# Scratch placement for the output-projection weight sums inside the score ring of a fused post-norm decoder layer

A Trainium2 kernel in raw Bass, reviewed for correctness before it was run.

## The reference

~~~python
import numpy as np
import jax
import jax.numpy as jnp
def _softmax(x, axis=-1):
    return jax.nn.softmax(x, axis=axis)
def _gelu(x):
    return jax.nn.gelu(x, approximate=True)
def _silu(x):
    return jax.nn.silu(x)
def _sigmoid(x):
    return jax.nn.sigmoid(x)
def _layernorm(x, axis=-1, eps=1e-05):
    m = jnp.mean(x, axis=axis, keepdims=True)
    v = jnp.var(x, axis=axis, keepdims=True)
    return (x - m) / jnp.sqrt(v + eps)
def _scatter_add(tgt, idx, src, axis=0):
    return tgt.at[idx].add(src)
def _segment_sum(src, seg, n):
    return jax.ops.segment_sum(src, seg, n)
kernel_name = 'mk_decoder_postln_d1_seqx_r8_bb6aeb'
def setup_inputs(seed: int=0):
    np.random.seed(seed)
    _w = jnp.asarray
    def _rec_inputs():
        import jax
        import jax.numpy as jnp
        _rk = jax.random.key(seed)
        x = -0.0003929 + 0.9999 * jax.random.normal(jax.random.fold_in(_rk, 1), (2, 256, 512), jnp.float32)
        _lenS = 256 - jax.random.randint(jax.random.fold_in(_rk, 7), (2,), 0, max(1, 256 // 4) + 1, jnp.int32)
        _lenS2 = 512 - jax.random.randint(jax.random.fold_in(_rk, 8), (2,), 0, max(1, 512 // 4) + 1, jnp.int32)
        _ctx_1024P = jax.random.normal(jax.random.fold_in(_rk, 11), (2, 16, 128), jnp.float32)
        _ctx_1024c = jax.random.dirichlet(jax.random.fold_in(_rk, 511), 0.3 * jnp.ones((16,), jnp.float32), (2, 512))
        _ctx_1024t = jnp.einsum('bsk,bkd->bsd', _ctx_1024c, _ctx_1024P)
        _ctx_1024t = _ctx_1024t * jax.lax.rsqrt(jnp.mean(jnp.square(_ctx_1024t)) + 1e-12) * 0.953939
        ctx_1024 = -1.39393e-06 + 0.999914 * (_ctx_1024t + 0.3 * jax.random.normal(jax.random.fold_in(_rk, 611), (2, 512, 128), jnp.float32))
        _validS = jnp.arange(256)[None, :] < _lenS[:, None]
        _validS2 = jnp.arange(512)[None, :] < _lenS2[:, None]
        _causal = jnp.tril(jnp.ones((256, 256), dtype=bool))
        mask_SxS2_ff0 = jnp.where(jnp.ones((256, 512), dtype=bool), 0.0, -1000000000.0).astype(jnp.float32)
        return (x, ctx_1024, mask_SxS2_ff0)
    x, ctx_1024, mask_SxS2_ff0 = _rec_inputs()
    def _L0_attn_setup():
        import jax, jax.numpy as jnp
        import numpy as np
        HIDDEN = 512
        N_HEADS = 32
        N_KV_HEADS = 8
        HEAD_DIM = HIDDEN // N_HEADS
        N_REP = N_HEADS // N_KV_HEADS
        KV_DIM = N_KV_HEADS * HEAD_DIM
        def _kaiming_uniform(key, out_f, in_f):
            bound = 1.0 / np.sqrt(in_f)
            return jax.random.uniform(key, (out_f, in_f), jnp.float32, -bound, bound)
        def bitnet_linear(x, weight, scale_param):
            s = jnp.maximum(jnp.mean(jnp.abs(weight), axis=1), 1e-08)
            binary_w = jnp.sign(weight / s[:, None])
            y = jnp.einsum('bsi,oi->bso', x, binary_w)
            y = y * (s * scale_param)[None, None, :]
            return jnp.nan_to_num(y, nan=0.0, posinf=1000000.0, neginf=-1000000.0)
        key = jax.random.key(seed)
        ks = jax.random.split(key, 5)
        return {'hidden_states': jax.random.normal(ks[0], (1, 256, HIDDEN), jnp.float32), 'q_weight': _kaiming_uniform(ks[1], HIDDEN, HIDDEN), 'q_scale': jnp.ones((HIDDEN,), jnp.float32), 'k_weight': _kaiming_uniform(ks[2], KV_DIM, HIDDEN), 'k_scale': jnp.ones((KV_DIM,), jnp.float32), 'v_weight': _kaiming_uniform(ks[3], KV_DIM, HIDDEN), 'v_scale': jnp.ones((KV_DIM,), jnp.float32), 'o_weight': _kaiming_uniform(ks[4], HIDDEN, HIDDEN), 'o_scale': jnp.ones((HIDDEN,), jnp.float32)}
    _L0_attn_all = _L0_attn_setup()
    _L0_attn_in = {k: v for k, v in _L0_attn_all.items() if k in ('q_weight', 'q_scale', 'k_weight', 'k_scale', 'v_weight', 'v_scale', 'o_weight', 'o_scale')}
    del _L0_attn_all
    def _L0_xattn_setup():
        import math
        import jax, jax.numpy as jnp
        import numpy as np
        N_HEADS = 32
        N_KV_HEADS = 8
        N_REP = N_HEADS // N_KV_HEADS
        HEAD_DIM = 512 // N_HEADS
        key = jax.random.key(seed)
        kq, kk, kv = jax.random.split(key, 3)
        B, S, T = (2, 256, 256)
        q = jax.random.normal(kq, (B, S, N_HEADS * HEAD_DIM), dtype=jnp.float32)
        k = jax.random.normal(kk, (B, T, N_KV_HEADS * HEAD_DIM), dtype=jnp.float32)
        v = jax.random.normal(kv, (B, T, N_KV_HEADS * HEAD_DIM), dtype=jnp.float32)
        mask = jnp.zeros((S, T), dtype=jnp.float32)
        return {'q': q, 'k': k, 'v': v, 'start_pos': 0, 'mask': mask}
    _L0_xattn_all = _L0_xattn_setup()
    _L0_xattn_in = {k: v for k, v in _L0_xattn_all.items() if k in ()}
    del _L0_xattn_all
    def _L0_ffn_setup():
        import jax, jax.numpy as jnp
        import numpy as np
        B_L, B_H = (4, 8)
        LIN_SLOPE, LIN_INTER, EST_T = (1.0, 0.0, 64.0)
        BATCH, SEQ, IN_F, OUT_F = (4, 256, 512, 512)
        MAX_BITS = 8
        def dequant_kbit(qweight, lut, bit):
            O, I32 = (qweight.shape[1], qweight.shape[2])
            shifts = jnp.arange(32, dtype=jnp.int32)
            idx = jnp.zeros((O, I32 * 32), dtype=jnp.int32)
            for p in range(bit):
                bits = (qweight[p][:, :, None] >> shifts & 1).reshape(O, I32 * 32)
                idx = idx | bits << p
            return jnp.take_along_axis(lut, idx, axis=1)
        key = jax.random.key(seed)
        k = jax.random.split(key, 5)
        x = jax.random.normal(k[0], (BATCH, SEQ, IN_F), dtype=jnp.float32)
        qweight = jax.random.randint(k[1], (MAX_BITS, OUT_F, IN_F // 32), 0, 2147483647, dtype=jnp.int32)
        lut4 = jax.random.normal(k[2], (OUT_F, 2 ** B_L), dtype=jnp.float32) * 0.02
        lut8 = jax.random.normal(k[3], (OUT_F, 2 ** B_H), dtype=jnp.float32) * 0.02
        bias = jax.random.normal(k[4], (OUT_F,), dtype=jnp.float32) * 0.01
        return {'x': x, 'qweight': qweight, 'lut4': lut4, 'lut8': lut8, 'bias': bias}
    _L0_ffn_all = _L0_ffn_setup()
    _L0_ffn_in = {k: v for k, v in _L0_ffn_all.items() if k in ('qweight', 'lut4', 'lut8', 'bias')}
    del _L0_ffn_all
    return {'x': x, 'ctx_1024': ctx_1024, 'mask_SxS2_ff0': mask_SxS2_ff0, 'L0_attn_q_weight': _L0_attn_in['q_weight'], 'L0_attn_q_scale': _L0_attn_in['q_scale'], 'L0_attn_k_weight': _L0_attn_in['k_weight'], 'L0_attn_k_scale': _L0_attn_in['k_scale'], 'L0_attn_v_weight': _L0_attn_in['v_weight'], 'L0_attn_v_scale': _L0_attn_in['v_scale'], 'L0_attn_o_weight': _L0_attn_in['o_weight'], 'L0_attn_o_scale': _L0_attn_in['o_scale'], 'L0_ffn_qweight': _L0_ffn_in['qweight'], 'L0_ffn_lut4': _L0_ffn_in['lut4'], 'L0_ffn_lut8': _L0_ffn_in['lut8'], 'L0_ffn_bias': _L0_ffn_in['bias']}
def reference(x, ctx_1024, mask_SxS2_ff0, L0_attn_q_weight, L0_attn_q_scale, L0_attn_k_weight, L0_attn_k_scale, L0_attn_v_weight, L0_attn_v_scale, L0_attn_o_weight, L0_attn_o_scale, L0_ffn_qweight, L0_ffn_lut4, L0_ffn_lut8, L0_ffn_bias):
    import jax
    import jax.numpy as jnp
    def _L0_attn_ref(hidden_states, q_weight, q_scale, k_weight, k_scale, v_weight, v_scale, o_weight, o_scale):
        import jax, jax.numpy as jnp
        import numpy as np
        HIDDEN = 512
        N_HEADS = 32
        N_KV_HEADS = 8
        HEAD_DIM = HIDDEN // N_HEADS
        N_REP = N_HEADS // N_KV_HEADS
        KV_DIM = N_KV_HEADS * HEAD_DIM
        def _kaiming_uniform(key, out_f, in_f):
            bound = 1.0 / np.sqrt(in_f)
            return jax.random.uniform(key, (out_f, in_f), jnp.float32, -bound, bound)
        def bitnet_linear(x, weight, scale_param):
            s = jnp.maximum(jnp.mean(jnp.abs(weight), axis=1), 1e-08)
            binary_w = jnp.sign(weight / s[:, None])
            y = jnp.einsum('bsi,oi->bso', x, binary_w)
            y = y * (s * scale_param)[None, None, :]
            return jnp.nan_to_num(y, nan=0.0, posinf=1000000.0, neginf=-1000000.0)
        b, s, _ = hidden_states.shape
        q = bitnet_linear(hidden_states, q_weight, q_scale)
        k = bitnet_linear(hidden_states, k_weight, k_scale)
        v = bitnet_linear(hidden_states, v_weight, v_scale)
        q = q.reshape(b, s, N_HEADS, HEAD_DIM).transpose(0, 2, 1, 3)
        k = k.reshape(b, s, N_KV_HEADS, HEAD_DIM).transpose(0, 2, 1, 3)
        v = v.reshape(b, s, N_KV_HEADS, HEAD_DIM).transpose(0, 2, 1, 3)
        k = jnp.repeat(k, N_REP, axis=1)
        v = jnp.repeat(v, N_REP, axis=1)
        scores = jnp.einsum('bhqd,bhkd->bhqk', q, k) / np.sqrt(HEAD_DIM)
        attn = jax.nn.softmax(scores, axis=-1)
        out = jnp.einsum('bhqk,bhkd->bhqd', attn, v)
        out = out.transpose(0, 2, 1, 3).reshape(b, s, HIDDEN)
        return bitnet_linear(out, o_weight, o_scale)
    def _L0_xattn_ref(q, k, v, start_pos, mask):
        import math
        import jax, jax.numpy as jnp
        import numpy as np
        N_HEADS = 32
        N_KV_HEADS = 8
        N_REP = N_HEADS // N_KV_HEADS
        HEAD_DIM = 512 // N_HEADS
        b, s, _ = q.shape
        t = k.shape[1]
        xq = q.reshape(b, s, N_KV_HEADS, N_REP, HEAD_DIM)
        xk = k.reshape(b, t, N_KV_HEADS, HEAD_DIM)
        xv = v.reshape(b, t, N_KV_HEADS, HEAD_DIM)
        scores = jnp.einsum('bsgrd,btgd->bgrst', xq, xk) / math.sqrt(HEAD_DIM)
        scores = scores + mask
        probs = jax.nn.softmax(scores.astype(jnp.float32), axis=-1).astype(q.dtype)
        out = jnp.einsum('bgrst,btgd->bsgrd', probs, xv)
        return out.reshape(b, s, N_HEADS * HEAD_DIM)
    def _L0_ffn_ref(x, qweight, lut4, lut8, bias):
        import jax, jax.numpy as jnp
        import numpy as np
        B_L, B_H = (4, 8)
        LIN_SLOPE, LIN_INTER, EST_T = (1.0, 0.0, 64.0)
        BATCH, SEQ, IN_F, OUT_F = (4, 256, 512, 512)
        MAX_BITS = 8
        def dequant_kbit(qweight, lut, bit):
            O, I32 = (qweight.shape[1], qweight.shape[2])
            shifts = jnp.arange(32, dtype=jnp.int32)
            idx = jnp.zeros((O, I32 * 32), dtype=jnp.int32)
            for p in range(bit):
                bits = (qweight[p][:, :, None] >> shifts & 1).reshape(O, I32 * 32)
                idx = idx | bits << p
            return jnp.take_along_axis(lut, idx, axis=1)
        e = jnp.linalg.norm(x, axis=-1) * LIN_SLOPE + LIN_INTER
        mask = e > EST_T
        w_l = dequant_kbit(qweight, lut4, B_L)
        w_h = dequant_kbit(qweight, lut8, B_H)
        y_l = jnp.einsum('bsi,oi->bso', x, w_l)
        y_h = jnp.einsum('bsi,oi->bso', x, w_h)
        y = jnp.where(mask[..., None], y_h, y_l) + bias
        return y
    x = _layernorm(x + _L0_attn_ref(x, L0_attn_q_weight, L0_attn_q_scale, L0_attn_k_weight, L0_attn_k_scale, L0_attn_v_weight, L0_attn_v_scale, L0_attn_o_weight, L0_attn_o_scale), axis=-1)
    x = _layernorm(x + _L0_xattn_ref(x, ctx_1024, ctx_1024, 0, mask_SxS2_ff0), axis=-1)
    x = _layernorm(x + _L0_ffn_ref(x, L0_ffn_qweight, L0_ffn_lut4, L0_ffn_lut8, L0_ffn_bias), axis=-1)
    return x
_drawn_inputs = setup_inputs
def setup_inputs(seed=0):
    import zlib
    import numpy as np
    out = dict(_drawn_inputs(seed))
    spreads = {'mask_SxS2_ff0': (0.0, 0.8),
     'L0_attn_q_scale': (1.0, 0.6),
     'L0_attn_k_scale': (1.0, 0.6),
     'L0_attn_v_scale': (1.0, 0.6),
     'L0_attn_o_scale': (1.0, 0.6)}
    factors = {'L0_attn_q_weight': 8.0,
     'L0_attn_k_weight': 7.203,
     'L0_attn_v_weight': 3.505,
     'L0_attn_o_weight': 3.456,
     'L0_ffn_bias': 6.304}
    for name, (base, spread) in spreads.items():
        noise = np.random.default_rng([zlib.crc32(name.encode()), seed]).standard_normal(out[name].shape)
        drawn = base * np.exp(spread * noise) if base else spread * noise
        out[name] = jnp.asarray(drawn.astype(out[name].dtype))
    for name, factor in factors.items():
        out[name] = (out[name] * factor).astype(out[name].dtype)
    return out
~~~

## The kernel before

This version failed with a data race:

~~~text
RaceCondition: Single-core race (core 0)
WRITE(SM) without proper synchronization with prior op READ(SM) which is Pool instruction #30, but this WRITE is only synchronized with Pool instructions through #28.
Prior Instruction I-198 :  PL TensorTensor out=[dt.float32@SM_set+6144:[[12288, 128], [1, 1024]]] in=[dt.float32@SM_set+6144:[[12288, 128], [1, 1024]], dt.bfloat16@SM_set:[[24576, 128], [1, 1024]]] op=AluOpType.subtract  update:S[pool_own]++1
Current Instruction I-1827 : DVE TensorReduce wait:S[ld_wo]>=16 out=[dt.float32@SM_set+256:[[12288, 128], [512, 2], [1, 256]]] in=[dt.float32@SM_set+4096:[[12288, 128], [1, 512], [512, 4]]] op=AluOpType.add axis=AxisListType.X apply_absolute_value=True  update:S[abs_ready]++1
~~~

Parts that the change does not touch are left out, as marked.

~~~python
from contextlib import ExitStack
import concourse.bass as bass
from concourse import mybir
F32 = mybir.dt.float32
BF16 = mybir.dt.bfloat16
I32 = mybir.dt.int32
U8 = mybir.dt.uint8
ALU = mybir.AluOpType
ACT = mybir.ActivationFunctionType
AX = mybir.AxisListType
P = 128
B, S, D = 2, 256, 512
T2 = 512
H, G, HD = 32, 8, 16
R = H // G
N = B * S
NT = N // P
DT = D // P
QT = S // P
KV = G * HD
VW = 32
Q_PART = (0, 0, 1, 1, 0, 2)
K_PART = (0, 1, 0, 1, 2, 0)
SLOTS = len(Q_PART)
KR = SLOTS * HD
MX_PARTS = 3
KRM = KR + MX_PARTS
MX_ROWS = MX_PARTS * R
HT = P // HD
EPS = 1e-5
LOWEST = -3.4e38
HUGE = 1e6
SAFE = 1e30
LUT = 16
PLANES = 4
EARLY = 2
LEAVES = 6
BITS = 32
WORDS = D // BITS
UNITS = 2 * B * G
SM_RING = 3
MX_RING = 4
L1 = B * G
X1_KEPT = {L1 + 9: 2, L1 + 10: 3}
ROWS_AHEAD = 2
SCORES_AHEAD = 3
PT_RING = 3
T_RING = 3
Q_SENDS = ((0, 0, 1), (0, 1, 2), (0, 2, 4), (1, 0, 4))
Q_FIRST = 3
SPREAD = (((0, 2), (4, 6)), ((0, 3), (7, 10)))
STEPS = (4, 3)
MORE_STEPS = ((G + 1, (0, 0, 6, 0, 6, 0, 0, 0, 4, 0)),
              (2 * G + 1, (0, 0, 0, 9, 0, 0, 0, 0)),
              (3 * G + 1, (0, 0, 0, 0, 0, 0, 0, 0)))
LAG = {"norm_x2": 0, "project_o": 1, "ffn": 1, "turn_x1": 1, "turn_o": 0, "turn_x2": 0, "turn_w": 0}
Q_STEPS = 5
AHEAD = 3
WARM = (28, 28)
def layer(u):
    return u // (B * G)
def batch(u):
    return u // G % B
def group(u):
    return u % G
def key_tiles(u):
    return (T2 if layer(u) else S) // P
def first_chunk(u):
    return sum(key_tiles(v) for v in range(u))
def fills(u):
    return R * QT if layer(u) else R
def row_block(u, i):
    return i % R * QT + i // R
def first_fill(u):
    return sum(fills(v) for v in range(u))
def head_rows(g):
    return slice(g * R % HT, g * R % HT + R)
def upcoming(u):
    if u + SCORES_AHEAD < L1:
        return [(u + SCORES_AHEAD, i) for i in range(fills(u + SCORES_AHEAD))]
    if L1 <= u + 2 < UNITS:
        return [(u + 2, i) for i in range(fills(u + 2))]
    return []
def table_plan():
    steps, fills_, free_at, merges = [], [], [(i, 0) for i in range(LEAVES)], 0
    for o in range(DT):
        held = []
        for n in range(LUT // 2):
            place, after = (-1, 0) if n == 0 else free_at.pop(0)
            fills_.append((o, n, place, after))
            steps.append(("leaf", o, n, place))
            held.append((0, place))
            while len(held) > 1 and held[-1][0] == held[-2][0]:
                level, source = held.pop()
                into = held.pop()[1]
                merges += 1
                steps.append(("merge", o, level + 1, into, source))
                free_at.append((source, merges))
                held.append((level + 1, into))
    return steps, fills_
def table_pace():
    steps, _ = table_plan()
    pace, left = {}, Q_STEPS + len(steps)
    for u in range(UNITS):
        for k in range(key_tiles(u)):
            busy = u in (G + 1, G + 2, G + 3) and k == 0 or layer(u) and k == 3
            pace[first_chunk(u) + k] = n = min(left, 0 if busy else 1)
            left -= n
    assert left == 0
    fill_pace, done, n = {}, -Q_STEPS, 0
    kinds = [s[0] for s in steps]
    for c in sorted(pace):
        done += pace[c]
        due = sum(k == "leaf" for k in kinds[:max(done + AHEAD, 0)])
        fill_pace[c] = due - n
        n = due
    return pace, fill_pace
def kernel_body(nc, x_tok, x_T, wq_T, wkv_T, wo_T, scales_in, v_scale, o_scale,
                ctx, ctx_T, mask, qweight, lut4, bias, out):
    SIDE = {c: [] for c in range(first_chunk(UNITS) + 1)}
    def side_at(c, what, t):
        SIDE[c].append((what, t))
    for b in range(B):
        for n, t in enumerate(range(b * QT, (b + 1) * QT)):
            at = first_chunk(G * (b + 1) + 1)
            side_at(at + SPREAD[b][0][n], "turn_o", t)
            side_at(at + SPREAD[b][0][n] + 1, "project_o", t)
            side_at(at + SPREAD[b][1][n], "turn_x1", t)
            at = first_chunk(B * G + G * (b + 1) + 1) if b < B - 1 else first_chunk(UNITS)
            late = b < B - 1
            side_at(at, "norm_x2", t)
            side_at(at + (5 + 2 * n) * late, "turn_x2", t)
            side_at(at + (16 + 2 * n) * late, "ffn", t)
    SIDE[first_chunk(UNITS)].sort(key=lambda s: ("norm_x2", "turn_x2", "ffn").index(s[0]))
    for o in range(DT):
        side_at(first_chunk(3 * G + 4) + o, "turn_w", o)
    EXTRA = {first_chunk(first) + n: count for first, counts in MORE_STEPS for n, count in enumerate(counts)}
    STEPS_LOW, FILLS_LOW = table_plan()
    PACE, FILL_PACE = table_pace()
    order = [s for c in sorted(SIDE) for s in SIDE[c] if s[0] != "norm_x2"]
    PS_USE = {what: n for n, what in enumerate(order)}
    with ExitStack() as stack:
        def sb(name, shape, dt=F32):
            return stack.enter_context(nc.sbuf_tensor(name, shape, dt))
        def sem(name):
            return stack.enter_context(nc.semaphore(name))
        ident = sb("ident", [P, P])
        ones = sb("ones", [P, P])
        xT = sb("xT", [P, DT, N])
        wqT = sb("wqT", [P, DT, D])
        wkvT = sb("wkvT", [P, DT, 2 * KV])
        woT = sb("woT", [P, DT, D])
        x = sb("x", [P, NT, D])
        O = sb("O", [P, NT, D])
        QA = sb("QA", [P, B, HT, DT, S], BF16)
        KA1 = sb("KA1", [P, G, N], BF16)
        KA2 = sb("KA2", [P, G, B * T2], BF16)
        V1 = sb("V1", [P, NT, G, VW])
        V2 = sb("V2", [P, B * T2 // P, G, VW])
        SM = sb("SM", [P, SM_RING, R * QT, T2])
        PTs = sb("PTs", [P, PT_RING, R * S])
        maskq = sb("maskq", [P, QT, T2])
        mx = sb("mx", [P, MX_RING, R * QT])
        mx_left = sb("mx_left", [P, R * QT])
        rsum = sb("rsum", [P, QT, R, 1])
        masks = sb("masks", [P, DT, PLANES, WORDS, 8], I32)
        leaf = sb("leaf", [P, LEAVES - DT, D])
        lut = sb("lut", [P, DT, LUT])
        vo_scales = maskq[:].rearrange("p q t -> p (q t)")[:, 0:KV + D]
        planes = sb("planes", [P, DT, PLANES, WORDS], I32)
        scl = sb("scl", [P, DT + 1])
        wsum = sb("wsum", [P, DT + 1])
        biasb = sb("biasb", [P, D])
        oT = sb("oT", [P, DT, P])
        xq = sb("xq", [P, 2, DT, P])
        parts = sb("parts", [P, 3, DT, S], BF16)
        tmp = sb("tmp", [P, D])
        bound = sb("bound", [P, 4])
        fits = sb("fits", [P, 2], I32)
        limit = sb("limit", [P, 4])
        guard_tmp = sb("guard_tmp", [P, 2, P])
        stats = sb("stats", [P, QT, 6])
        mv = sb("mv", [P, QT, 2])
        var = sb("var", [P, QT])
        root = sb("root", [P, 3, QT])
        def free(slot, start, size):
            return SM[:, slot].rearrange("p a t -> p (a t)")[:, start:start + size]
        wq_raw = free(0, 0, DT * D).rearrange("p (i o) -> p i o", i=DT)
        wkv_raw = free(0, DT * D, DT * 2 * KV).rearrange("p (i o) -> p i o", i=DT)
        abs_q = free(0, DT * (D + 2 * KV), D)
        abs_kv = free(0, DT * (D + 2 * KV) + D, 2 * KV)
        wo_raw = free(1, 0, DT * D).rearrange("p (i o) -> p i o", i=DT)
        cT = free(1, DT * D, B * T2)
        cN = free(1, DT * D + B * T2, B * T2)
        qf = (free(2, 0, DT * S).rearrange("p (o n) -> p o n", o=DT), SM[:, 2, DT:2 * DT, S:T2])
        kf = free(2, 2 * T2, N)
        abs_o = SM[:, 0, 0:D // S, S:T2]
        sv = free(2, 3 * T2, KV)
        identb = free(2, 3 * T2 + KV, P // 2).bitcast(BF16)
        mxb = free(2, 3 * T2 + KV + P // 2, QT * P).bitcast(BF16).rearrange("p (a q n) -> p a q n", a=2, q=QT)
        mx_rows = SM[0:MX_ROWS, 2, DT, 0:S].bitcast(BF16).rearrange("p (a n) -> p a n", a=2)
        so = tmp[:]
        B_COL = 8
        q_parts = [flat[:, 0:3 * DT * S].rearrange("p (s o n) -> p s o n", s=3, o=DT)
                   for flat in (O[:].rearrange("p t d -> p (t d)").bitcast(BF16), x[:].rearrange("p t d -> p (t d)").bitcast(BF16))]
        k_parts = V2[:].rearrange("p a g v -> p (a g v)").bitcast(BF16)[:, 0:3 * N].rearrange("p (s n) -> p s n", s=3)
        c_parts = free(0, 0, DT * D).bitcast(BF16)[:, 0:3 * B * T2].rearrange("p (s n) -> p s n", s=3)
        bit = masks[:].rearrange("p o c w b -> p o c (w b)").bitcast(U8).rearrange("p o c (w b k) -> p o c w k b", w=WORDS, k=4)
        OT = wkvT[:, 0, :]
        x2T = wkvT[:, 1:3, :].rearrange("p a (b n) -> p (a b) n", n=P)
        w_low = xT
        def place(n, o):
            return w_low[:, o] if n < 0 else wqT[:, n] if n < DT else leaf[:, n - DT]
        def by_dim(row):
            return row.rearrange("p (o d h) -> p o h d", o=DT, d=HD)
        def inputs(row):
            return row.rearrange("p (w k b) -> p w k b", w=WORDS, k=4)
        w_lowT = wqT
        PT = stack.enter_context(nc.psum_tensor("PT", [P, T_RING, 512], F32))
        PA = stack.enter_context(nc.psum_tensor("PA", [P, 2, 512], F32))
        PO = stack.enter_context(nc.psum_tensor("PO", [P, 512], F32))
        PM = stack.enter_context(nc.psum_tensor("PM", [P, 512], F32))
        PS = stack.enter_context(nc.psum_tensor("PS", [P, 512], F32))
        def q_psum(b, o):
            bank = 2 * b + o // 2
            return (PS[:] if bank == 3 else PT[:, bank, :])[:, (o % 2) * S:(o % 2 + 1) * S]
        LAST_BANKS = {("turn_x2", NT - 1): PA[:, 0], ("ffn", NT - 2): PA[:, 1], ("ffn", NT - 1): PT[:, 0]}
        def ps_bank(what, t):
            return LAST_BANKS.get((what, t), PS[:])
        ld_planes = sem("ld_planes")
        ld_x = sem("ld_x")
        ld_wq = sem("ld_wq")
        ld_wkv = sem("ld_wkv")
        ld_scales = sem("ld_scales")
        ld_wo = sem("ld_wo")
        ld_xn = sem("ld_xn")
        ld_ctx = sem("ld_ctx")
        ld_mask = sem("ld_mask")
        ld_lut = sem("ld_lut")
        const_ready = sem("const_ready")
        pool_own = sem("pool_own")
        dve_own = sem("dve_own")
        guarded = sem("guarded")
        act_own = sem("act_own")
        leaf_filled = sem("leaf_filled")
        merged = sem("merged")
        signs = sem("signs")
        abs_ready = sem("abs_ready")
        sums_ready = sem("sums_ready")
        scales = sem("scales")
        wo_scaled = sem("wo_scaled")
        q_ready = sem("q_ready")
        q_out = sem("q_out")
        v_out = sem("v_out")
        q_split = sem("q_split")
        c_split = sem("c_split")
        v2_ready = sem("v2_ready")
        mx_split = sem("mx_split")
        rows_full = sem("rows_full")
        rows_out = sem("rows_out")
        rows_in = [sem(f"rows_in{i}") for i in range(2)]
        qa_ready = [sem(f"qa_ready{n}") for n in range(len(Q_SENDS))]
        ka1_ready = sem("ka1_ready")
        ka2_ready = sem("ka2_ready")
        a_full = sem("a_full")
        sm_ready = sem("sm_ready")
        sub_done = sem("sub_done")
        t_full = sem("t_full")
        exp_done = sem("exp_done")
        pv_done = sem("pv_done")
        po_free = sem("po_free")
        pm_full = sem("pm_full")
        pm_free = sem("pm_free")
        ps_full = sem("ps_full")
        ps_free = sem("ps_free")
        x1_ready = sem("x1_ready")
        x1_kept = sem("x1_kept")
        x2_ready = sem("x2_ready")
        x1_split = sem("x1_split")
        qa2_first = [sem(f"qa2_first{b}") for b in range(B)]
        qa2_rest = [sem(f"qa2_rest{b}") for b in range(B)]
        y_ready = sem("y_ready")
        y_sent = sem("y_sent")
        block = stack.enter_context(nc.Block())
        def dma_tile(eng, dst, src, s):
            eng.dma_start(dst, src).then_inc(s, 16)
        @block.sync
        def _(sp):
            dma_tile(sp, wkv_raw, wkv_T.rearrange("(t p) n -> p t n", p=P), ld_wkv)
            dma_tile(sp, xT[:], x_T.rearrange("(t p) n -> p t n", p=P), ld_x)
            dma_tile(sp, wq_raw, wq_T.rearrange("(t p) n -> p t n", p=P), ld_wq)
            dma_tile(sp, cT, ctx_T, ld_ctx)
            dma_tile(sp, cN.rearrange("p (t d) -> p t d", d=KV), ctx.rearrange("(t p) d -> p t d", p=P), ld_ctx)
            dma_tile(sp, wo_raw, wo_T.rearrange("(t p) n -> p t n", p=P), ld_wo)
            dma_tile(sp, lut[:], lut4, ld_lut)
            dma_tile(sp, biasb[:], bias.rearrange("(a o) -> a o", a=1).broadcast_to([P, D]), ld_lut)
            def send_k(ka, source, ready):
                for s in range(SLOTS):
                    dma_tile(sp, ka[s * HD:(s + 1) * HD, :, :], source[:, K_PART[s]], ready)
            def send_q(n):
                b, o0, o1 = Q_SENDS[n]
                sp.wait_ge(q_split, 2 + n)
                for s in range(SLOTS):
                    dma_tile(sp, QA[s * HD:(s + 1) * HD, b, :, o0:o1, :], q_parts[b][:, Q_PART[s], o0:o1, :], qa_ready[n])
            sp.wait_ge(q_split, 1)
            send_k(KA1, k_parts, ka1_ready)
            for n in range(len(Q_SENDS)):
                send_q(n)
            sp.wait_ge(qa_ready[-1], 16 * SLOTS)
            dma_tile(sp, x[:], x_tok.rearrange("(t p) d -> p t d", p=P), ld_xn)
            sp.wait_ge(c_split, 1)
            send_k(KA2, c_parts, ka2_ready)
            sp.wait_ge(scales, 4)
            dma_tile(sp, maskq[:], mask.rearrange("(t p) k -> p t k", p=P), ld_mask)
            def rows_of_x1(b, o0, o1, ready):
                for s in range(SLOTS):
                    dma_tile(sp, QA[s * HD:(s + 1) * HD, b, :, o0:o1, :], parts[:, Q_PART[s], o0:o1, :], ready)
            for b in range(B):
                sp.wait_ge(x1_split, QT * (b + 1))
                sp.wait_ge(a_full, first_fill(G * (b + 1)))
                sp.wait_ge(t_full, 2 * first_chunk(G * (b + 1)))
                rows_of_x1(b, 0, EARLY * R * HD // P, qa2_first[b])
                rows_of_x1(b, EARLY * R * HD // P, DT, qa2_rest[b])
            for t in range(NT):
                sp.wait_ge(y_ready, t + 1)
                dma_tile(sp, out[t * P:(t + 1) * P, :], O[:, t, :], y_sent)
            sp.wait_ge(y_sent, 16 * NT)
        @block.gpsimd
        def _(pool):
            own = [0]
            def link(ins):
                own[0] += 1
                ins.then_inc(pool_own, 1)
                pool.wait_ge(pool_own, own[0])
            nc.gpsimd.memset(ones[:], 1.0)
            link(nc.gpsimd.memset(ident[:], 0.0))
            nc.gpsimd.affine_select(out=ident[:], in_=ident[:], compare_op=ALU.not_equal, fill=1.0, base=0,
                                    pattern=[[-1, P]], channel_multiplier=1).then_inc(const_ready, 1)
            link(nc.gpsimd.memset(V1[:], 0.0))
            nc.gpsimd.memset(V1[:, :, :, HD:HD + 1], 1.0).then_inc(const_ready, 1)
            pool.wait_ge(const_ready, 2)
            nc.gpsimd.memset(KA1[KR:KRM], -1.0).then_inc(const_ready, 1)
            pool.wait_ge(const_ready, 3)
            link(nc.gpsimd.memset(mxb, 0.0))
            nc.gpsimd.tensor_copy(identb, ident[:]).then_inc(const_ready, 1)
            def split_maxima(u):
                pool.wait_ge(sm_ready, first_fill(u + 1))
                if u >= 2:
                    pool.wait_ge(rows_full, u - 1)
                split_ = [mxb[:, u % 2, :, s * R:(s + 1) * R].rearrange("p q r -> p r q") for s in range(MX_PARTS)]
                whole = mx[:, u % MX_RING, :].rearrange("p (r q) -> p r q", q=QT)
                left = mx_left[:].rearrange("p (r q) -> p r q", q=QT)
                link(nc.gpsimd.tensor_copy(split_[0], whole))
                link(nc.gpsimd.tensor_tensor(left, whole, split_[0], ALU.subtract))
                link(nc.gpsimd.tensor_copy(split_[1], left))
                nc.gpsimd.tensor_tensor(split_[2], left, split_[1], ALU.subtract).then_inc(mx_split, 1)
            def send_maxima(u):
                pool.wait_ge(rows_out, u + 1)
                b, g = batch(u), group(u)
                dma_tile(pool, QA[KR:KRM, b, head_rows(g), g * R // HT, :], mx_rows[:, u % 2, :], rows_in[u % 2])
            def split_context():
                pool.wait_ge(ld_ctx, 32)
                pool.wait_ge(abs_ready, 2)
                pool.wait_ge(signs, 2)
                link(nc.gpsimd.tensor_copy(c_parts[:, 0], cT))
                yield
                link(nc.gpsimd.tensor_tensor(cT, cT, c_parts[:, 0], ALU.subtract))
                yield
                link(nc.gpsimd.tensor_copy(c_parts[:, 1], cT))
                yield
                nc.gpsimd.tensor_tensor(c_parts[:, 2], cT, c_parts[:, 1], ALU.subtract).then_inc(c_split, 1)
                yield
                pool.wait_ge(ka1_ready, 16 * SLOTS)
                link(nc.gpsimd.memset(V2[:], 0.0))
                yield
                link(nc.gpsimd.memset(V2[:, :, :, HD:HD + 1], 1.0))
                nc.gpsimd.tensor_copy(V2[:, :, :, 0:HD], cN.rearrange("p (t g d) -> p t g d", g=G, d=HD)).then_inc(v2_ready, 1)
                yield
                pool.wait_ge(signs, 3)
                pool.wait_ge(scales, 4)
                for i in range(DT):
                    nc.gpsimd.tensor_tensor(woT[:, i, :], woT[:, i, :], so, ALU.mult).then_inc(wo_scaled, 1)
                    yield
            def shift(u):
                for i in range(R * QT):
                    pool.wait_ge(sm_ready, first_fill(u) + i + 1)
                    n = row_block(u, i)
                    row = SM[:, u % SM_RING, n, :]
                    nc.gpsimd.tensor_scalar(row, row, -1.0, mx[:, u % MX_RING, n:n + 1], ALU.mult, ALU.add).then_inc(sub_done, 1)
            between = split_context()
            for u in range(L1):
                split_maxima(u)
                send_maxima(u)
                if u >= 1:
                    next(between, None)
            for _ in between:
                pass
# ... lines 398 to 489 left out
        def _(dve):
# ... lines 491 to 613 left out
            def maxima(u, i):
# ... lines 615 to 618 left out
                if layer(u):
# ... lines 620 to 628 left out
                    n = row_block(u, i)
                    vec.tensor_tensor_reduce(SM[:, u % SM_RING, n, :], PA[:, f % 2, :], maskq[:, n % QT, :], 1.0, LOWEST,
                                             ALU.add, ALU.max, mx[:, u % MX_RING, n:n + 1]).then_inc(sm_ready, 1)
                    tick()
# ... lines 633 to 731 left out
            for u in range(UNITS):
                ahead = upcoming(u)
                if u == 1:
                    dve.wait_ge(ld_wo, 16)
                    vec.tensor_reduce(abs_o, wo_raw.rearrange("p i (a o) -> p a o i", o=S), AX.X, ALU.add,
                                      apply_absolute_value=True).then_inc(abs_ready, 1)
                if u == 3:
# ... lines 739 to 757 left out
        def _(pe):
# ... lines 759 to 795 left out
            def scores(u, i):
# ... lines 797 to 813 left out
                if layer(u):
                    h, q = g * R + row_block(u, i) // QT, row_block(u, i) % QT
                    last = mm(PA[:, f % 2, :], QA[0:KR, b, h % HT, h // HT, q * P:(q + 1) * P], KA2[0:KR, g, b * T2:(b + 1) * T2], start=True, stop=True)
                else:
                    for q in range(QT):
# ... lines 819 to 843 left out
            def turn(u, k, j):
# ... lines 845 to 847 left out
                for i in range(4 * j, 4 * j + 4):
                    if k == 0:
                        pe.wait_ge(sub_done, R * QT * (u - L1) + i // QT + (i % QT) * R + 1)
                    last = nc.tensor.transpose(PT[:, n % T_RING, (i % 4) * P:(i % 4 + 1) * P],
                                               SM[:, u % SM_RING, i, k * P:(k + 1) * P], ident[:])
                last.then_inc(t_full, 1)
            def product(u, k):
# ... lines 855 to 860 left out
                V = V2 if layer(u) else V1
# ... lines 862 to 925 left out
            for u in range(UNITS):
                ahead = upcoming(u)
                for k in range(key_tiles(u)):
# ... lines 929 to 942 left out
                    if u == 2 and k == 0:
                        pe.wait_ge(q_out, 1 + B * DT)
                        sums(PS[:], abs_o, D, 3).then_inc(sums_ready, 1)
                    if k == 1 and u >= 1:
                        turn_unit(u - 1)
# ... lines 948 to 955 left out
_OUT = ((B, S, D), "float32")
def kernel(**inputs):
# ... lines 958 to 965 left out
    wkv = np.concatenate([by_dim(wk), wv], axis=0)
    ctx = a["ctx_1024"].reshape(B * T2, KV)
    lay = {
        "x_tok": x, "x_T": x.T, "wq_T": by_dim(a["L0_attn_q_weight"]).T, "wkv_T": wkv.T, "wo_T": a["L0_attn_o_weight"].T,
# ... lines 970 to 977 left out
    for name, v in lay.items():
        v = np.ascontiguousarray(v)
        arrays[f"in_{name}"] = v
        args.append(nc.dram_tensor(f"in_{name}", v.shape, mybir.dt.from_np(v.dtype), kind="ExternalInput").ap())
    out = nc.dram_tensor("out_0", (N, D), F32, kind="ExternalOutput").ap()
# ... lines 983 to 986 left out
~~~

## The change

The kernel packs its start-up scratch into the score ring `SM`, which holds no scores until the second attention layer. This version gives `abs_o`, the per-partition absolute sums of the output-projection weight, a place in the third ring slot beside the query scratch and the row-maximum staging. The context split can then keep its bf16 parts in the first slot while the vector engine forms `abs_o` during unit 1 and TensorE sums it over partitions in unit 2.

~~~diff
--- before.py
+++ after.py
@@ -193,9 +193,9 @@
         cT = free(1, DT * D, B * T2)
         cN = free(1, DT * D + B * T2, B * T2)
         qf = (free(2, 0, DT * S).rearrange("p (o n) -> p o n", o=DT), SM[:, 2, DT:2 * DT, S:T2])
         kf = free(2, 2 * T2, N)
-        abs_o = SM[:, 0, 0:D // S, S:T2]
+        abs_o = SM[:, 2, DT + 1:DT + 1 + D // S, 0:S]
         sv = free(2, 3 * T2, KV)
         identb = free(2, 3 * T2 + KV, P // 2).bitcast(BF16)
         mxb = free(2, 3 * T2 + KV + P // 2, QT * P).bitcast(BF16).rearrange("p (a q n) -> p a q n", a=2, q=QT)
         mx_rows = SM[0:MX_ROWS, 2, DT, 0:S].bitcast(BF16).rearrange("p (a n) -> p a n", a=2)
~~~

## The check

The check is the build for the chip, then a run in the instruction-level simulator with its race detector on. The run must end, and the outputs must be finite and agree with the reference within bounds. The ways it can end:

A. it passes
B. a data race: two accesses to the same memory (SBUF, PSUM or DRAM) that nothing orders, a PSUM bank conflict among them
C. a semaphore race: a wait that different increments can meet, or an increment or clear that is not ordered with a wait and can change what the wait sees
D. deadlock or hang: instructions wait on each other for ever, whether the build finds the cycle, the simulator stops, or the run times out
E. NaN or inf turns up in an output or on the way
F. wrong values: finite, but they differ from the reference by more than the check allows
G. a read of memory that was never written or still holds another tile's data, or an access out of bounds
H. the build refuses the kernel: no space, an operand or instruction that the hardware rules do not allow, or a check of the builder such as low-precision accumulation
I. the chip stops the program with an error

## The review, before the run

**What the old place hit.** `c_parts` takes 3·1024 bf16, which is floats 0–1535 of slot 0. The old `abs_o` covered floats 256–511 and 768–1023 there. DVE wrote them at `u == 1` while Pool was splitting the context. The overlap was real, and nothing made DVE wait for Pool.

**Map of slot 2 (8 rows of 512 floats, DT = 4, S = 256).**
- `qf[0]` is 0–1023, `kf` 1024–1535, `sv` 1536–1663, `identb` 1664–1727, `mxb` 1728–1983.
- `mx_rows` is row 4, columns 0–255, so 2048–2303, on 12 partitions.
- `qf[1]` is rows 4–7, columns 256–511: 2304–2559, 2816–3071, 3328–3583, 3840–4095.
- The new `abs_o` is rows 5 and 6, columns 0–255: 2560–2815 and 3072–3327.

These ranges are disjoint. `abs_o` sits in the gaps between the rows of `qf[1]`. Only a checker that compares bounding ranges could object; the reported patterns carry full steps and counts.

**Ring use.** In the visible code the ring writes scores to `SM` only under `if layer(u)`. Layer-1 units begin at 16, so slot 2 is first filled by unit 17, through `upcoming(15)`. No DMA or memset lands in the new range earlier. DVE at `u == 1` is therefore its first writer.

**Writer to reader.** The reduce waits `ld_wo` at 16 and increments `abs_ready`. It is the third increment, after those for the kv and q weights. PE at `u == 2` calls `sums(PS[:], abs_o, D, 3)`, whose last argument matches that count. Pool's `pool.wait_ge(abs_ready, 2)` still means the first two sums, and a later third increment does no harm.

**Reader to next writer.** Unit 17 overwrites rows 5 and 6 only after DVE has `a_full` for PE scores issued long after the unit-2 sums. TensorE completes in order, so the old read is finished. `sums_ready` gives a second ordering.

**Slot 0 now.** `c_parts` overlaps only `wq_raw`. Pool waits `abs_ready` 2 and `signs` 2 before its first write. `abs_q` and `abs_kv` begin at 3072 and 3584, beyond 1535. Unit 18 refills the slot after `ka2_ready` should have released PE.

**Slot 1.** `wo_raw`, `cT` and `cN` are unchanged. Unit 16 refills the slot at `u == 14`. Pool's context reads finish by its unit 6, and later `mx_split` increments carry that order through PE to DVE.

**PS bank.** PE waits `q_out` at `1 + B * DT` = 9 before the sums overwrite the last query bank. The next listed PS use is the output turn in unit 9, long after the scale work at `u == 3`.

**Progress.** `split_context` has ten steps, taken at Pool units 1–10, so the fourth `wo_scaled` comes at unit 10. Projection of the first attention tile is scheduled around unit 9. With rows prepared two units ahead, Pool's unit 10 appears to need PE only through unit 8. This is tight but not circular, and the change does not alter it.

**Shape, build and numerics.** The output is still `[P, 2, 256]` with a row step of 512, and the rhs keeps its 512 columns. All partitions start at 0 and the dtype is unchanged. The previous version built and reached simulation with the same pattern. Every word of `abs_o` is written before PE reads it, and the arithmetic is the same.

**Least trusted place.** The earlier run stopped at DVE unit 1, so it is no evidence for what follows: reuse of `tmp` as `so`, reuse of `O` over `q_parts[0]`, and the layer-1 refill of slot 2 over `mxb` and `mx_rows`. Several of those waits are in omitted lines. A second, older race could surface there, but the moved buffer creates no new conflict.

Chances: A 0.75, B 0.12, C 0.01, D 0.03, E 0.01, F 0.05, G 0.01, H 0.01, I 0.01.

Forecast: A.

## The result

The version passed the check. It also gave the right result on a Trainium2 chip.

## Why

The failed run names the pair. DVE's `TensorReduce` for `abs_o` wrote `SM` floats 256–511 and 768–1023. Pool's `TensorTensor` subtract, `link(nc.gpsimd.tensor_tensor(cT, cT, c_parts[:, 0], ALU.subtract))`, read the bf16 pattern at offset 0, which is floats 0–511. They met on 256–511. DVE was ordered with Pool only through #28, and the read was #30. The change adds no wait; it moves the buffer, and the next run passed. With only that line different, the two runs settle that the address overlap caused the reported race.

**The new range is empty while it is live.** A row of slot 2 holds 512 floats.
- `abs_o = SM[:, 2, DT + 1:DT + 1 + D // S, 0:S]` is rows 5 and 6, columns 0–255: floats 2560–2815 and 3072–3327 of the slot.
- `qf[1]`, `SM[:, 2, DT:2 * DT, S:T2]`, takes columns 256–511 of rows 4 to 7.
- `mx_rows` takes columns 0–255 of row 4.
- `qf[0]`, `kf`, `sv`, `identb` and `mxb` end by float 1983.

Three small slips would have overlapped a neighbour (not run). Starting at `DT` lays row 4 over `mx_rows`. Columns `S:T2` lie on `qf[1]`. A contiguous `free(2, 5 * T2, D)` covers 2560–3071 and cuts into `qf[1]` at 2816. Whether each overlap would have been a race depends on lifetimes in lines left out.

**Slot 0.** `c_parts` fills floats 0–1535. The one other listed view that overlaps those floats is now `wq_raw`, and Pool first waits `pool.wait_ge(abs_ready, 2)` and `pool.wait_ge(signs, 2)`. `abs_q` and `abs_kv` start at 3072 and 3584. The old `abs_o` also covered half of `c_parts[:, 1]`, so that overlap went away with the move too.

**Producer to consumer.** The reduce waits `dve.wait_ge(ld_wo, 16)` and increments `abs_ready`. At unit 2 TensorE calls `sums(PS[:], abs_o, D, 3)`. The body of `sums` is left out; the 3 fits a wait for the third `abs_ready`, and the clean run agrees.

**Reuse as a score slot.** Units below 16 write no scores into `SM` in the visible code. `upcoming(14)` prepares unit 16 and `upcoming(15)` prepares unit 17. Since 17 % 3 is 2, rows 5 and 6 are overwritten about thirteen units after TensorE read them. DVE takes those scores from `PA`, which TensorE fills after its unit-2 sums. A layer-1 unit prepared into slot 2 before that read would have broken this (not run).

**Shape and progress.** The view is still `[P, 2, 256]` with a row step of 512, so the output pattern and the matmul width are unchanged. No semaphore count or order of instructions changes, so the edit gives no new way to block.

**Not settled.** The passing run goes to the end of the program, so the later reuses of `tmp`, `O` and slot 2 that it executes are clean in it. Which waits protect each of them cannot be read where lines are left out. The outcome of the old layout with the race ignored was not run.

## On a chip

A simulator pass leaves open how the independent engines interleave at the chip's own speeds; the Trainium skill's architecture overview says they run in parallel and synchronize only through semaphores. Here the chip also gave the right result, which supports the ordering on that run. No repeated chip runs are shown.

## The review in hindsight

The forecast was right. The deciding step was the map of slot 2: "`abs_o` sits in the gaps between the rows of `qf[1]`." Together with the first refill at unit 17 and the unchanged `abs_ready` handover to TensorE, it covered both the place and the lifetime of the moved buffer, as far as the printed lines show them.

One statement is too strong: "nothing made DVE wait for Pool." The tool said that the DVE write was synchronized with Pool through #28. What was missing was order with #30.

The place of least trust was well chosen, because the failed run could say nothing about later reuse. The passing run has now covered it. Calling the reduce the third `abs_ready` increment was an inference from `sums(PS[:], abs_o, D, 3)`, since the first two increments are in lines left out.

## What to carry to other kernels

When a race is cured by moving a scratch buffer instead of adding a wait, write out the new range in elements against every view of that memory, including strided ones whose gaps are being used. Then find the first writer, the last reader and the next reuse of the slot. A run that stopped at a race says nothing about what comes after it, so check later reuses of the same memory separately.
